# A change to a kernel

A Trainium2 kernel in raw Bass. Each change is traced through the code before it is run; then its result is given, and at the end why.

## The kernel

This version passes the check below. Parts that the changes do not touch are left out, as marked.

~~~python
from contextlib import ExitStack
import concourse.bass as bass
from concourse import mybir
F32 = mybir.dt.float32
BF16 = mybir.dt.bfloat16
F16 = mybir.dt.float16
I32 = mybir.dt.int32
ALU = mybir.AluOpType
ACT = mybir.ActivationFunctionType
AX_X = mybir.AxisListType.X
# ... lines 11 to 16 stand in the diff
SG = 4
DW = 3
CHUNK_W = 16
HBATCH = 4
HTILE = 4
# ... lines 22 to 28 left out
SETW = 33
def ceil_div(a, b):
    return (a + b - 1) // b
def gnn_program(nc, x, src, dst, typ, rel, msg_w, msg_b, upd_w, upd_b, gate_w, gate_b,
                W1l, b1l, W1r, W2l, b2l, W2r, out):
    N, D = x.shape
    E = src.shape[0]
    NREL = rel.shape[0]
    C = D // 4
    DH = D // P
    assert D == 256
    NB = ceil_div(N, P)
# ... lines 41 to 43 left out
    EFULL = E // P
    EREM = E - EFULL * P
    NG = ceil_div(NCH, GC)
    EB = ceil_div(NG * GC, P)
    RK = next(k for k in range(ceil_div(NREL, P), NREL + 1) if NREL % k == 0)
    RP = NREL // RK
# ... lines 50 to 55 left out
    SGC = SG * GC
    SGW = 8 * ceil_div(int(SGC * P * N / E) + 24, 8)
# ... lines 58 to 64 stand in the diff
    SLOPE = GC * P * N / E
    SLACK = ceil_div(3 * int(E ** 0.5) * N, E)
# ... lines 67 to 73 stand in the diff
    table_rel = nc.dram_tensor("table_relations", (NREL, RW), F32, kind="Internal").ap()
    counts = nc.dram_tensor("edge_counts", (WD * DW, P, NB, SGW), BF16, kind="Internal").ap()
    tables = [nc.dram_tensor(f"table_h{k}", (N, D), F32, kind="Internal").ap() for k in (1, 2, 3)]
    with ExitStack() as ctx:
        def sem(name):
            return ctx.enter_context(nc.semaphore(name))
        def sb(name, shape, dt=F32, scope=None):
            return (scope or ctx).enter_context(nc.sbuf_tensor(name, shape, dt))
        bank = [ctx.enter_context(nc.psum_tensor(f"bank{i}", [P, 512], F32)) for i in range(8)]
# ... lines 83 to 85 left out
        agg = arena[:, 0:DH * AGGW].rearrange("p (h n) -> p h n", h=DH)
# ... lines 87 to 89 left out
        row_w = {"block_rows": max(NB * TW, sum(pass0_w.values())), "rel_parts": RK * 3 * RW // 2, "seg_row": AGGW}
# ... lines 91 to 93 left out
        def lent_rows(name, rows=P, widths=pass0_w):
            at = sum(w for n, w in list(widths.items())[:list(widths).index(name)])
            return rows_arena[0:rows, at:at + widths[name]]
        type_idx = sb("type_idx", [P, EB * P], I32)
        src_idx = sb("src_idx", [P, EB * P], I32)
        dst_f = sb("dst_f", [P, EB * P])
        dst_local = sb("dst_local", [P, NG * GC])
        base0 = sb("base0", [P, NG])
        base_cur = sb("base_cur", [P, NG])
        base_int = sb("base_int", [1, NG], I32)
        base_step = sb("base_step", [P, 1])
# ... lines 105 to 111 stand in the diff
        ddst = sb("ddst", [P, NB])
        s_sum = sb("s_sum", [P, NB])
# ... lines 114 to 124 left out
        seg_row = lent_rows("seg_row", SETW, row_w)
        pick = sb("pick", [SETW, 2], F32, pass0)
        setup = ExitStack()
        def lent(name, rows=P):
            at = sum(w for n, w in list(arena_w.items())[:list(arena_w).index(name)])
# ... lines 130 to 231 left out
        with nc.Block() as block:
# ... lines 233 to 252 left out
            def _(act):
# ... lines 254 to 273 left out
                for i, n in enumerate(w_order):
                    act.wait_ge(s_wT, i + 1)
                    ps = turned_bank[:, :]
# ... lines 277 to 289 left out
            def _(pool):
                done = [0]
                def step(ins):
                    done[0] += 1
                    ins.then_inc(s_pool, 1)
                    pool.wait_ge(s_pool, done[0])
                pool.memset(x_rows[:, NB - 1, :], 0.0).then_inc(s_x_pad, 1)
                step(pool.memset(ident[:], 0.0))
                step(pool.affine_select(out=ident[:], in_=ident[:], compare_op=ALU.not_equal, fill=1.0,
                                        base=0, pattern=[[-1, P]], channel_multiplier=1))
                pool.memset(ones[:], 1.0).then_inc(s_const, 1)
                pool.iota(iota_b[:], pattern=[[1, P]], base=0, channel_multiplier=0,
# ... lines 302 to 308 stand in the diff
                pool.iota(least[:, 0, :], pattern=[[1, NG]], base=0, channel_multiplier=0,
                          allow_small_or_imprecise_dtypes=True).then_inc(s_const, 1)
                pool.wait_ge(s_w, 16 * n_w_dmas)
                for a, n in enumerate(("msg", "upd")):
# ... lines 313 to 319 left out
                    pool.sem_inc(s_K, 1)
# ... lines 321 to 351 left out
            def _(dve):
                done = [0]
                def step(ins):
                    done[0] += 1
                    ins.then_inc(s_v, 1)
                    dve.wait_ge(s_v, done[0])
# ... lines 358 to 375 left out
                def window_base():
# ... lines 377 to 380 left out
                    dve.sem_inc(s_first_cp, 1)
                    step(dve.tensor_scalar(least[:, 1, :], least[:, 0, :], SLOPE, -float(SLACK), ALU.mult, ALU.add))
                    step(dve.tensor_scalar(least[:, 2, :], least[:, 1, :], 2.0 * SLACK, None, ALU.add))
                    step(dve.tensor_tensor(least[:, 0, :], base0[0:1, :], least[:, 1, :], ALU.is_lt))
                    step(dve.tensor_tensor(least[:, 1, :], base0[0:1, :], least[:, 2, :], ALU.is_gt))
# ... lines 386 to 400 stand in the diff
                    step(dve.scalar_tensor_tensor(out=src_dst_key[:], in0=idx_f[:, 1, C0:C0 + NDP], scalar=float(CHUNK_W),
                                                  in1=from_first, op0=ALU.mult, op1=ALU.add))
# ... lines 403 to 520 left out
        def pass0_tiles():
            return (lent_rows("types_i", RP).bitcast(I32).rearrange("p (r e) -> p r e", r=TYPES),
                    lent_rows("types_h", RP).bitcast(F16).rearrange("p (r e) -> p r e", r=2),
                    lent_rows("type_hot", RP).bitcast(BF16).rearrange("p (r k e) -> p r k e", r=2, k=RK),
                    lent_rows("msg").rearrange("p (r c f) -> p r c f", r=2, c=GC))
        def edge_pass(k):
# ... lines 527 to 530 left out
            with ExitStack() as tmp, ExitStack() as rctx:
                def lsem(name):
                    return rctx.enter_context(nc.semaphore(f"{name}_{k}"))
# ... lines 534 to 538 left out
                s_hot_d = lsem("s_hotd")
                s_seg = lsem("s_seg")
                s_add = lsem("s_add")
                s_free = lsem("s_free")
# ... lines 543 to 568 left out
                with nc.Fori(0, rounds) as _round:
                    with nc.Block() as block:
# ... lines 571 to 615 left out
                        def _(dve):
                            dve.tensor_tensor(dst_local[:, :].rearrange("p (g c) -> p g c", c=GC),
                                              dst_f[:, 0:NG * GC].rearrange("p (g c) -> p g c", c=GC),
                                              base_cur[:, :].unsqueeze(2).to_broadcast([P, NG, GC]),
                                              ALU.subtract).then_inc(s_base, 1)
                            dve.tensor_copy(base_int[:, :], base_cur[0:1, :]).then_inc(s_base, 1)
                            if first:
                                dve.memset(types_i, 0).then_inc(s_init, 1)
                                dve.memset(msg, 0.0).then_inc(s_base, 1)
                                dve.wait_ge(s_base, 3)
                                dve.memset(msg[:, :, :, D + SETW - 1], 1.0).then_inc(s_base, 1)
                            dve.wait_ge(s_base, 4 if first else 2)
                            def type_hots(g):
                                dve.wait_ge(s_types_h, g + 1)
# ... lines 630 to 635 left out
                            def window_hots(g):
# ... lines 637 to 643 stand in the diff
                            def messages(g):
                                dve.wait_ge(s_rows[g % ring], rows_full(g))
                                if g >= 2:
                                    dve.wait_ge(s_seg, g - 1)
# ... lines 648 to 652 left out
                                dve.wait_ge(s_msg, GC * g + chunks_of(g))
                                dve.sem_inc(s_free, 1)
                            def add_window(g):
                                dve.wait_ge(s_seg, g + 1)
                                if g >= 1:
                                    dve.wait_ge(s_add, g)
                                at = dve.value_load(base_int[0:1, g:g + 1], min_val=0, max_val=N - 1)
                                ps = seg_bank[g % 2][:, 0:DH * WINDOW].rearrange("p (h w) -> p h w", h=DH)
                                if first:
                                    dst_row = seg_row[:, bass.ds(at, WINDOW)]
                                    dve.tensor_tensor(dst_row, dst_row,
                                                      seg_bank[g % 2][0:SETW, DH * WINDOW:(DH + 1) * WINDOW], ALU.add)
                                dst_cols = agg[:, :, bass.ds(at, WINDOW)]
                                dve.tensor_tensor(dst_cols, dst_cols, ps, ALU.add).then_inc(s_add, 1)
# ... lines 667 to 763 left out
        def node_stage(k):
# ... lines 765 to 768 left out
            with ExitStack() as tmp:
                def lsem(name):
                    stage_sems.append(tmp.enter_context(nc.semaphore(f"{name}_n{k}")))
                    return stage_sems[-1]
# ... lines 773 to 847 left out
                        def step(ins):
                            track(ins)
                            dve.wait_ge(s_c, done[0])
# ... lines 851 to 871 left out
                                step(dve.scalar_tensor_tensor(out=vec[:, b % 2, :], in0=bias["msg"][:, :],
                                                              scalar=s_sum[:, b:b + 1], in1=ps,
                                                              op0=ALU.mult, op1=ALU.add))
# ... lines 875 to 983 left out
        def one_round_layer(k):
            first, final = k == 0, k == 3
            norm = first or final
            ring = RING0 if first else RING
# ... lines 988 to 992 left out
            groups = NG if first else G0
# ... lines 994 to 1012 stand in the diff
                return P if order[j] < NFULL else NREM
            def counts_at(slot):
# ... lines 1015 to 1018 left out
            assert all(a + 2 < t for a, t in zip(split_slot, split_step))
# ... lines 1020 to 1025 stand in the diff
            with ExitStack() as tmp:
                layer_sems = []
# ... lines 1028 to 1048 stand in the diff
                    s_types = [lsem(f"s_types{i}") for i in range(TYPES)]
                    s_types_h, s_type_hot, s_rel_mm, s_msg = (lsem(n) for n in ("s_typesh", "s_typehot", "s_relmm", "s_msg"))
# ... lines 1051 to 1054 left out
                    s_count_out = [lsem(f"s_count_out{i}") for i in range(COUNT_BUFS)]
                    s_rdeg, s_ddst, s_vT, s_vT_cp, s_o = (
# ... lines 1057 to 1062 stand in the diff
                    hT = sb(f"fhT{k}", [P, 2, D], F32, tmp)
                    parts = (lent_rows("parts", P, split_w).bitcast(BF16)
# ... lines 1065 to 1068 left out
                    s_batch = [lsem(f"s_batch{i}") for i in range(2)]
                    s_tile = [lsem(f"s_tile{i}") for i in range(ATILES)]
# ... lines 1071 to 1077 stand in the diff
                def node_tile(j):
                    return work[:, j % WORK, :]
                def tile_of(u):
# ... lines 1081 to 1084 left out
                with nc.Block() as block:
                    @block.gpsimd
# ... lines 1087 to 1093 stand in the diff
                                    out=rows[:, g % ring, c, :], out_offset=None, in_=table[:, :],
                                    in_offset=bass.IndirectOffsetOnAxis(ap=src_idx[:, col:col + 1], axis=0),
                                ).then_inc(s_rows[g % ring], 16)
                            for i, c in enumerate(pool_rel(g)):
# ... lines 1098 to 1101 left out
                                ).then_inc(s_rows[g % ring], 16)
                    @block.sync
                    def _(sp):
# ... lines 1105 to 1114 stand in the diff
                            n, b = rows_of(j), order[j]
                            sp.dma_start(h_in[0:n, j % HB, :], table[b * P:b * P + n, :]).then_inc(s_h[j % HB], 16)
# ... lines 1117 to 1186 left out
                    @block.scalar
                    def _(act):
# ... lines 1189 to 1199 stand in the diff
                                    if s == split_slot[i]:
                                        act.wait_ge(s_batch[i % 2], 16 * sum(batch_dmas(q) for q in range(i % 2, i + 1, 2)))
                                        act.copy(parts[:, b:b + n, 0, :], half).then_inc(s_part1, 1)
                                    if s == split_slot[i] + 1:
                                        act.wait_ge(s_rest, i + 1)
                                        act.copy(parts[:, b:b + n, 1, :], half).then_inc(s_part2, 1)
                                for j in at(s, -1):
# ... lines 1207 to 1209 left out
                                    act.copy(hT[:, j % 2, :], bank[6][:, 0:D]).then_inc(s_hT_cp, 1)
                            if first:
# ... lines 1212 to 1214 left out
                                for b in at(s, 3):
# ... lines 1216 to 1218 left out
                                    act.copy(vT[:, b % 2, :], bank[7][:, 0:D]).then_inc(s_vT_cp, 1)
# ... lines 1220 to 1223 left out
                            else:
                                for b in at(s, 1):
                                    act.wait_ge(s_y, b + 1)
                                    act.activation(node_tile(b), node_tile(b), ACT.Relu).then_inc(s_ready, 1)
                    @block.vector
                    def _(dve):
                        done = [0]
                        def track(ins):
                            done[0] += 1
                            ins.then_inc(s_c, 1)
                        def step(ins):
                            track(ins)
                            dve.wait_ge(s_c, done[0])
# ... lines 1237 to 1267 stand in the diff
                            if g >= 2:
                                dve.wait_ge(s_seg, g - 1)
                            for c in range(chunks_of(g)):
# ... lines 1271 to 1276 left out
                                dve.tensor_tensor(msg[:, g % 2, c, 0:D + 1], relation,
# ... lines 1278 to 1295 stand in the diff
                            dve.tensor_scalar(lo_hot[:, i % 2, :], iota_b[:, :], src_lo[:, i:i + 1], None, ALU.is_equal)
                            dve.tensor_scalar(key_hot[:, i % 2, :], iota_key[:, :], src_dst_key[:, i:i + 1], None,
                                              ALU.is_equal).then_inc(s_count_hot, 1)
                        def count_add(i):
# ... lines 1300 to 1306 left out
                            at_col = dve.value_load(chunk_at[0:1, i:i + 1], min_val=0, max_val=SGW - CHUNK_W)
# ... lines 1308 to 1315 left out
                        def split_rest(i):
# ... lines 1317 to 1319 left out
                            dve.tensor_tensor(half, half, parts[:, b:b + n, 0, :], ALU.subtract).then_inc(s_rest, 1)
                        def split_last(i):
# ... lines 1322 to 1324 left out
                            dve.tensor_tensor(parts[:, b:b + n, 2, :], h_batch[:, i % 2, 0:n, :],
# ... lines 1326 to 1332 stand in the diff
                                for h in range(DH):
                                    cols = agg[:, h, bass.ds(at_col, SGW)]
# ... lines 1335 to 1337 left out
                            dve.sem_inc(s_dense_added, 1)
# ... lines 1339 to 1343 left out
                        def clear(b):
                            dve.memset(agg[:, :, b * P:(b + 1) * P], 0.0)
                        def take(b):
                            dve.wait_ge(s_a, b + 1)
                            ps = sum_bank[b % 2][:, 0:D]
                            if first:
                                dve.wait_ge(s_ddst, b + 1)
                                dve.wait_ge(s_work[b % WORK], 16 * (b // WORK + 1))
                                if b >= 2:
                                    dve.wait_ge(s_vT, b - 1)
                                step(dve.scalar_tensor_tensor(out=vec[:, b % 2, :], in0=bias["msg"][:, :],
                                                              scalar=s_sum[:, b:b + 1], in1=ps,
                                                              op0=ALU.mult, op1=ALU.add))
                                dve.scalar_tensor_tensor(out=vec[:, b % 2, :], in0=vec[:, b % 2, :],
                                                         scalar=ddst[:, b:b + 1], in1=node_tile(b),
                                                         op0=ALU.mult, op1=ALU.add).then_inc(s_take, 1)
# ... lines 1360 to 1377 left out
                        def give(b):
# ... lines 1379 to 1381 left out
                            dve.sem_inc(s_y, 1)
# ... lines 1383 to 1388 left out
                        def normalise(b):
                            dve.wait_ge(s_std, b + 1)
                            dve.tensor_scalar(node_tile(b), node_tile(b), mv[:, b, 0:1], rstd[:, 1, b:b + 1],
                                              ALU.subtract, ALU.mult).then_inc(s_ready, 1)
                        if first:
                            for g in range(min(2, NG)):
                                type_hots(g)
                            for i in counts_at(0):
# ... lines 1397 to 1405 stand in the diff
                                if s + 2 < NG:
# ... lines 1407 to 1409 left out
                                for i in counts_at(s):
# ... lines 1411 to 1418 stand in the diff
                                for i in range(len(batches_h)):
                                    if split_slot[i] + 1 == s:
# ... lines 1421 to 1428 stand in the diff
                                for b in at(s, 2):
# ... lines 1430 to 1445 left out
                    def _(pe):
                        def relations(g):
                            pe.wait_ge(s_type_hot, g + 1)
                            for c in range(chunks_of(g)):
# ... lines 1450 to 1452 left out
                                if r >= 2:
                                    before, chunk = made[r - 2]
# ... lines 1455 to 1486 stand in the diff
                                pe.wait_ge(s_counted, i)
                            for h, (lo, hi) in enumerate(halves):
# ... lines 1489 to 1516 left out
                        def z_product(j):
                            pe.wait_ge(s_hT_cp, j + 1)
                            if j >= 1:
                                pe.wait_ge(s_take, j)
                            for h in range(DH):
                                last = pe.matmul(bank[7][:, 0:D], hT[:, j % 2, h * P:(h + 1) * P], wT[Wr][:, h, :],
                                                 start=(h == 0), stop=(h == DH - 1))
# ... lines 1524 to 1538 stand in the diff
                                pe.wait_ge(s_take, before)
                            for h in range(DH):
                                last = pe.matmul(sum_bank[j % 2][:, 0:D], agg[:, h, b * P:(b + 1) * P],
                                                 wT[Wl][:, h, :], start=(h == 0), stop=(h == DH - 1))
                            last.then_inc(s_a, 1)
                        def turn(b):
                            pe.wait_ge(s_take, b + 1)
# ... lines 1546 to 1559 left out
                        for s in range(slots):
                            if first:
                                if s < NG:
# ... lines 1563 to 1568 stand in the diff
                                    product(b)
                                for b in at(s, 3):
                                    turn(b)
# ... lines 1572 to 1581 stand in the diff
                                    if unit_slot[u] == s:
# ... lines 1583 to 1599 left out
def kernel(**inputs):
# ... lines 1601 to 1606 left out
    for name in _INS:
        a = _np.ascontiguousarray(inputs[name])
        arrays[f"in_{name}_dram"] = a
        args.append(nc.dram_tensor(f"in_{name}_dram", a.shape, _mybir.dt.from_np(a.dtype), kind="ExternalInput").ap())
# ... lines 1611 to 1614 left out
~~~

## The check

Each version is built for the chip and then run in the instruction-level simulator with its race detector on. The run must end, and the outputs must be finite and agree with the reference within bounds. A version can fail by a data race, a semaphore race, a deadlock, NaN or inf, wrong values, a read of memory that it has not written, or a refusal by the build. The simulator fills memory that was never written with NaN and refuses most reads of bytes that still belong to an earlier tile. The race detector takes semaphore waits and drains, with what follows from them, as order. Queue order serves between TensorE's matmuls and transposes, except in the row-tile case below; on another engine it does not order a compute instruction's write after an earlier compute instruction's read, whatever the distance. It also counts as data races, when nothing orders them, two engines on one PSUM bank and 32-partition quadrant, reads included; two matmuls from different row tiles of one tiling mode into one bank and quadrant; and two Pool instructions in which different Q7 cores both read or both write the same 16 partitions, the cores being counted from each operand's start partition. A wait on an engine's compute instruction covers its earlier compute instructions. Most reads of SBUF or PSUM bytes last written under another tensor's name are refused, padding included.

## Change 1, to the kernel above

~~~diff
--- before.py
+++ after.py
@@ -11,6 +11,8 @@
 P = 128
 WINDOW = 48
 GC = 4
+GW = 3
+WIDE = 128
 TYPES = 3
 POOL_REL = ((0, 1),)
 RING0, RING = 4, 4
@@ -58,7 +60,7 @@
     HH = ceil_div(NB, 2)
     TPW = ceil_div(NB, HTILE)
     assert G0 > 0 and DW * SGW <= 512 and HH * CHUNK_W <= 512 and NG + NDP <= 508
-    AGGW = NB * P + max(WINDOW, SGW)
+    AGGW = NB * P + max(WINDOW, WIDE, SGW)
     TW = D + 4
     RW = D + 2
     assert N < PAD_DST and EB <= 8 and NB <= 128
@@ -67,7 +69,7 @@
     def first_dst_at_least(g):
         return int(SLOPE * g - SLACK) - 1
     def dst_below(g):
-        return int(SLOPE * g + SLACK) + 2 + WINDOW
+        return int(SLOPE * g + SLACK) + 2 + WIDE
     def chunks_of(g):
         return min(GC, NCH - GC * g)
     table0 = nc.dram_tensor("table_scaled_x", (N, TW), F32, kind="Internal").ap()
@@ -105,7 +107,7 @@
         rounds_int = sb("rounds_int", [1, 1], I32)
         ident = sb("ident", [P, P])
         ones = sb("ones", [P, P])
-        iota_w = sb("iota_w", [P, WINDOW])
+        iota_w = sb("iota_w", [P, WIDE])
         wT = {n: sb(f"wT_{n}", [P, DH, D]) for n in ("msg", "upd", "W1l", "W1r", "W2l", "W2r")}
         bias = {n: sb(f"bias_{n}", [P, D]) for n in ("msg", "upd", "b1l", "b2l")}
         rdeg = sb("rdeg", [P, NB])
@@ -302,7 +304,7 @@
                           allow_small_or_imprecise_dtypes=True).then_inc(s_const, 1)
                 pool.iota(iota_key_f, pattern=[[1, NB * CHUNK_W]], base=0, channel_multiplier=0,
                           allow_small_or_imprecise_dtypes=True).then_inc(s_const, 1)
-                pool.iota(iota_w[:], pattern=[[1, WINDOW]], base=0, channel_multiplier=0,
+                pool.iota(iota_w[:], pattern=[[1, WIDE]], base=0, channel_multiplier=0,
                           allow_small_or_imprecise_dtypes=True).then_inc(s_const, 1)
                 pool.iota(type_id[:], pattern=[[RP, RK]], base=0, channel_multiplier=1,
                           allow_small_or_imprecise_dtypes=True).then_inc(s_const, 1)
@@ -386,15 +388,20 @@
                     step(dve.tensor_tensor(least[:, 0, :], least[:, 0, :], least[:, 1, :], ALU.add))
                     step(dve.tensor_reduce(small[0:1, 3:4], least[:, 0, :], AX_X, ALU.add))
                     local = dst_local[:, :]
-                    step(dve.tensor_tensor(local.rearrange("p (g c) -> p g c", c=GC),
-                                           dst_f[:, 0:NG * GC].rearrange("p (g c) -> p g c", c=GC),
-                                           base0[:, :].unsqueeze(2).to_broadcast([P, NG, GC]), ALU.subtract))
+                    for g0, n in ((0, NG // GW * GW), (NG // GW * GW, NG % GW)):
+                        if n:
+                            per = min(n, GW)
+                            span = slice(g0 * GC, (g0 + n) * GC)
+                            step(dve.tensor_tensor(local[:, span].rearrange("p (w c) -> p w c", c=per * GC),
+                                                   dst_f[:, span].rearrange("p (w c) -> p w c", c=per * GC),
+                                                   base0[:, g0:g0 + n:per].unsqueeze(2)
+                                                   .to_broadcast([P, n // per, per * GC]), ALU.subtract))
                     real = [(P, 0, EFULL)] + ([(EREM, EFULL, EFULL + 1)] if EREM else [])
                     for rows, c0, c1 in real:
                         if c1 > c0:
                             dve.tensor_scalar(outside[0:rows, 0, c0:c1], local[0:rows, c0:c1], 0.0, None, ALU.is_lt)
                             step(dve.tensor_scalar(outside[0:rows, 1, c0:c1], local[0:rows, c0:c1],
-                                                   float(WINDOW - 1), None, ALU.is_gt))
+                                                   float(WIDE - 1), None, ALU.is_gt))
                     step(dve.tensor_reduce(small[:, 0:1], outside[:, :, :].rearrange("p a c -> p (a c)"), AX_X, ALU.add))
                     from_first = outside[:, 0, 0:NDP]
                     step(dve.tensor_tensor(from_first, dst_f[:, C0:C0 + NDP], chunk_first[:], ALU.subtract))
@@ -637,7 +644,7 @@
                                 if g >= 2:
                                     dve.wait_ge(s_seg, g - 1)
                                 dve.tensor_tensor(hot[:, g % 2, :, :],
-                                                  iota_w[:, :].unsqueeze(1).to_broadcast([P, GC, WINDOW]),
+                                                  iota_w[:, 0:WINDOW].unsqueeze(1).to_broadcast([P, GC, WINDOW]),
                                                   dst_local[:, g * GC:(g + 1) * GC].unsqueeze(2)
                                                   .to_broadcast([P, GC, WINDOW]),
                                                   ALU.is_equal).then_inc(s_hot_d, 1)
@@ -994,19 +1001,25 @@
             units = 0 if first else WD * NB
             unit_slot = [3 + u * (groups - 3 - EARLY) // units for u in range(units)]
             added_slot = [unit_slot[NB * (w + 1) - 1] for w in range(0 if first else WD)]
-            last_group, last_dense = [], []
+            windows = ceil_div(groups, GW)
+            def last_quad(w):
+                return min(groups, GW * (w + 1)) - 1
+            TURN = 2 if first else 1
+            def turned_at(slot):
+                return [w for w in range(windows) if last_quad(w) + TURN == slot]
+            last_window, last_dense = [], []
             for b in range(NB):
-                last_group.append(max([g for g in range(groups) if first_dst_at_least(g) < P * (b + 1)
-                                       and (first or dst_below(g) > P * b)], default=-1))
+                last_window.append(max([w for w in range(windows) if first_dst_at_least(GW * w) < P * (b + 1)
+                                        and (first or dst_below(GW * w) > P * b)], default=-1))
                 last_dense.append(max([w for w in range(len(added_slot)) if
                                        first_dst_at_least(G0 + SG * DW * w) < P * (b + 1)], default=-1))
-            ready = [max(last_group[b] + 2, added_slot[last_dense[b]] + 1 if last_dense[b] >= 0 else 0) for b in range(NB)]
+            ready = [max(last_quad(last_window[b]) + TURN + 1 if last_window[b] >= 0 else 0, added_slot[last_dense[b]] + 1 if last_dense[b] >= 0 else 0) for b in range(NB)]
             order = sorted(range(NB), key=lambda b: (ready[b], b))
             start = []
             for j, b in enumerate(order):
                 start.append(max([ready[b]] + ([start[j - 1] + 1 + first] if j else []) +
                                  ([start[j - WORK] + 10] if j >= WORK and norm else [])))
-            slots = max(start[-1] + 8, groups + 2)
+            slots = max(start[-1] + 8, groups + TURN)
             def at(slot, after):
                 return [j for j in range(NB) if start[j] + after == slot]
             def rows_of(j):
@@ -1020,6 +1033,8 @@
             batches_h = [(b, min(HBATCH, NB - b)) for b in range(0, NB, HBATCH)]
             def pool_rel(g):
                 return [c for c in POOL_REL[g % len(POOL_REL)] if c < chunks_of(g)] if first else []
+            def made_edges(g):
+                return min(E, (GC * g + len(pool_rel(g))) * P), min(E, (GC * g + chunks_of(g)) * P)
             made = [(g, c) for g in range(NG) for c in range(chunks_of(g)) if c not in pool_rel(g)] if first else []
             def products(g):
                 return sum(chunks_of(i) - len(pool_rel(i)) for i in range(g))
@@ -1028,21 +1043,33 @@
                 def lsem(name):
                     layer_sems.append(tmp.enter_context(nc.semaphore(f"{name}_f{k}")))
                     return layer_sems[-1]
-                hot = sb(f"fhot{k}", [P, 2, GC, WINDOW], F32, tmp)
                 stats = sb(f"fstats{k}", [P, 2, 6], F32, tmp)
                 mv = sb(f"fmv{k}", [P, NB, 2], F32, tmp)
                 rstd = sb(f"frstd{k}", [P, 2, NB], F32, tmp)
                 work = sb(f"work{k}", [P, WORK, D], F32, tmp)
                 s_rows = [lsem(f"s_rows{i}") for i in range(ring)]
-                s_start, s_hot_d, s_seg, s_add, s_free = (lsem(n) for n in ("s_start", "s_hotd", "s_seg", "s_add", "s_free"))
+                s_start, s_hot_d, s_seg, s_add, s_free, s_evac, s_turned = (
+                    lsem(n) for n in ("s_start", "s_hotd", "s_seg", "s_add", "s_free", "s_evac", "s_turned"))
+                window_sum = dst_f[:, 0:2 * (D + 2)].rearrange("p (r f) -> p r f", r=2)
                 s_c, s_a, s_take, s_y, s_var, s_std, s_ready = (
                     lsem(n) for n in ("s_c", "s_a", "s_take", "s_y", "s_var", "s_std", "s_ready"))
                 s_work = [lsem(f"s_work{i}") for i in range(WORK)] if norm else []
                 s_store = [lsem(f"s_store{i}") for i in range(WORK)]
                 if first:
-                    rows = lent_rows("rows").rearrange("p (r c f) -> p r c f", r=ring, c=GC)
-                    rel_rows = lent_rows("rel_rows").rearrange("p (r c f) -> p r c f", r=ring, c=max(map(len, POOL_REL)))
-                    types_i, types_h, type_hot, msg = pass0_tiles()
+                    made_w = max(GC - len(i) for i in POOL_REL) * P
+                    fast_w = {"rows": ring * GC * TW, "rel_rows": ring * max(map(len, POOL_REL)) * RW,
+                              "msg": 2 * GC * (D + 2), "hot": 2 * GC * WIDE, "types_i": TYPES * made_w,
+                              "types_h": made_w, "type_hot": RK * made_w}
+                    assert sum(fast_w.values()) <= row_w["block_rows"]
+                    rows = lent_rows("rows", P, fast_w).rearrange("p (r c f) -> p r c f", r=ring, c=GC)
+                    rel_rows = (lent_rows("rel_rows", P, fast_w)
+                                .rearrange("p (r c f) -> p r c f", r=ring, c=max(map(len, POOL_REL))))
+                    msg = lent_rows("msg", P, fast_w).rearrange("p (r c f) -> p r c f", r=2, c=GC)
+                    hot = lent_rows("hot", P, fast_w).rearrange("p (r c w) -> p r c w", r=2, c=GC)
+                    types_i = lent_rows("types_i", RP, fast_w).bitcast(I32).rearrange("p (r e) -> p r e", r=TYPES)
+                    types_h = lent_rows("types_h", RP, fast_w).bitcast(F16).rearrange("p (r e) -> p r e", r=2)
+                    type_hot = (lent_rows("type_hot", RP, fast_w).bitcast(BF16)
+                                .rearrange("p (r k e) -> p r k e", r=2, k=RK))
                     vec = sb("fvec", [P, 2, D], F32, tmp)
                     vT = sb("fvT", [P, 2, D], F32, tmp)
                     degs = sb("fdegs", [P, NB], F32, tmp)
@@ -1057,6 +1084,7 @@
                         lsem(n) for n in ("s_rdeg", "s_ddst", "s_vT", "s_vTcp", "s_o"))
                 else:
                     rows = sb(f"frows{k}", [P, ring, GC, width], F32, tmp)
+                    hot = sb(f"fhot{k}", [P, 2, GC, WIDE], F32, tmp)
                     Wr, bl = ("W1r", "b1l") if k == 1 else ("W2r", "b2l")
                     HB = 2
                     h_in = sb(f"fh_in{k}", [P, HB, D], F32, tmp)
@@ -1071,7 +1099,9 @@
                     s_hT, s_hT_cp, s_z = (lsem(n) for n in ("s_hT", "s_hTcp", "s_z"))
                     s_part1, s_rest, s_part2, s_parts, s_tile_used, s_dense_added = (
                         lsem(n) for n in ("s_part1", "s_rest", "s_part2", "s_parts", "s_tile_used", "s_dense_added"))
-                seg_bank = [bank[4], bank[5]]
+                seg_bank = [bank[4], bank[4]] if first else [bank[4], bank[5]]
+                turned = bank[5][:, 0:3 * P] if first else bank[6][:, D:D + 2 * P]
+                sum_cols = D + 2 if first else D
                 sum_bank = [bank[6], bank[6]] if first else [bank[0], bank[1]]
                 def rows_full(g):
                     return 16 * sum(chunks_of(i) + len(pool_rel(i)) for i in range(g % ring, g + 1, ring))
@@ -1087,7 +1117,7 @@
                     def _(pool):
                         for g in range(groups):
                             if g >= ring:
-                                pool.wait_ge(s_free, g - ring + 1)
+                                pool.wait_ge(s_free if first else s_seg, g - ring + 1)
                             for c in range(chunks_of(g)):
                                 col = g * GC + c
                                 pool.indirect_dma_start(
@@ -1105,10 +1135,12 @@
                         def load_types(g):
                             if g >= TYPES:
                                 sp.wait_ge(s_types_h, g - TYPES + 1)
-                            n = min(GC * P, E - g * GC * P)
-                            sp.dma_start(types_i[:, g % TYPES, 0:n],
-                                         typ[g * GC * P:g * GC * P + n].rearrange("(a e) -> a e", a=1)
-                                         .to_broadcast([RP, n])).then_inc(s_types[g % TYPES], 16)
+                            lo, hi = made_edges(g)
+                            if lo == hi:
+                                return
+                            sp.dma_start(types_i[:, g % TYPES, 0:hi - lo],
+                                         typ[lo:hi].rearrange("(a e) -> a e", a=1)
+                                         .to_broadcast([RP, hi - lo])).then_inc(s_types[g % TYPES], 16)
                         def load_h(j):
                             if j >= HB:
                                 sp.wait_ge(s_hT, j - HB + 1)
@@ -1189,11 +1221,17 @@
                         for s in range(slots):
                             if first and s < NG:
                                 for g in ([0, 1, 2] if s == 0 else [s + 2]):
-                                    if g < NG:
+                                    if g < NG and made_edges(g)[0] < made_edges(g)[1]:
                                         act.wait_ge(s_types[g % TYPES], 16 * (g // TYPES + 1))
                                         if g >= 2:
                                             act.wait_ge(s_type_hot, g - 1)
                                         act.copy(types_h[:, g % 2, :], types_i[:, g % TYPES, :]).then_inc(s_types_h, 1)
+                            for w in turned_at(s + 1):
+                                act.wait_ge(s_seg, last_quad(w) + 1)
+                                if w >= 2:
+                                    act.wait_ge(s_turned, w - 1)
+                                act.copy(window_sum[:, w % 2, 0:sum_cols],
+                                         seg_bank[w % 2][:, 0:sum_cols]).then_inc(s_evac, 1)
                             if not first:
                                 for i, (b, n) in enumerate(batches_h):
                                     half = h_batch[:, i % 2, 0:n, :]
@@ -1237,31 +1275,31 @@
                         if first:
                             dve.memset(types_i, 0)
                             step(dve.memset(msg, 0.0))
-                            step(dve.memset(msg[:, :, :, D + SETW - 1], 1.0))
+                            step(dve.memset(msg[:, :, :, D + 1], 1.0))
                             dve.memset(work[:], 0.0).then_inc(s_start, 1)
                         else:
                             step(dve.memset(h_in[:], 0.0))
                             step(dve.memset(h_batch, 0.0))
                             dve.memset(work[:], 0.0).then_inc(s_start, 1)
                         def type_hots(g):
-                            lo, hi = len(pool_rel(g)) * P, chunks_of(g) * P
-                            dve.wait_ge(s_types_h, g + 1)
+                            n = (chunks_of(g) - len(pool_rel(g))) * P
                             if g >= 2:
                                 dve.wait_ge(s_rel_mm, products(g - 1))
-                            if lo == hi:
+                            if n == 0:
                                 dve.sem_inc(s_type_hot, 1)
                                 return
+                            dve.wait_ge(s_types_h, g + 1)
                             for kk in range(RK):
-                                last = dve.tensor_scalar(type_hot[:, g % 2, kk, lo:hi], types_h[:, g % 2, lo:hi],
+                                last = dve.tensor_scalar(type_hot[:, g % 2, kk, 0:n], types_h[:, g % 2, 0:n],
                                                          type_id[:, kk:kk + 1], None, ALU.is_equal)
                             last.then_inc(s_type_hot, 1)
                         def window_hots(g):
                             if g >= 2:
                                 dve.wait_ge(s_seg, g - 1)
                             dve.tensor_tensor(hot[:, g % 2, :, :],
-                                              iota_w[:, :].unsqueeze(1).to_broadcast([P, GC, WINDOW]),
+                                              iota_w[:, :].unsqueeze(1).to_broadcast([P, GC, WIDE]),
                                               dst_local[:, g * GC:(g + 1) * GC].unsqueeze(2)
-                                              .to_broadcast([P, GC, WINDOW]),
+                                              .to_broadcast([P, GC, WIDE]),
                                               ALU.is_equal).then_inc(s_hot_d, 1)
                         def messages(g):
                             dve.wait_ge(s_rows[g % ring], rows_full(g))
@@ -1278,18 +1316,19 @@
                                                   rows[:, g % ring, c, 0:D + 1], ALU.mult).then_inc(s_msg, 1)
                             dve.wait_ge(s_msg, GC * g + chunks_of(g))
                             dve.sem_inc(s_free, 1)
-                        def add_window(g):
-                            at_col = dve.value_load(base_int[0:1, g:g + 1], min_val=0, max_val=N - 1)
-                            dve.wait_ge(s_seg, g + 1)
-                            if g >= 1:
-                                dve.wait_ge(s_add, g)
-                            ps = seg_bank[g % 2][:, 0:DH * WINDOW].rearrange("p (h w) -> p h w", h=DH)
+                        def add_window(w):
+                            at_col = dve.value_load(base_int[0:1, GW * w:GW * w + 1], min_val=0, max_val=N - 1)
+                            dve.wait_ge(s_turned, w + 1)
+                            if w >= 1:
+                                dve.wait_ge(s_add, w)
                             if first:
-                                dst_row = seg_row[:, bass.ds(at_col, WINDOW)]
-                                dve.tensor_tensor(dst_row, dst_row,
-                                                  seg_bank[g % 2][0:SETW, DH * WINDOW:(DH + 1) * WINDOW], ALU.add)
-                            dst_cols = agg[:, :, bass.ds(at_col, WINDOW)]
-                            dve.tensor_tensor(dst_cols, dst_cols, ps, ALU.add).then_inc(s_add, 1)
+                                dst_row = seg_row[0:2, bass.ds(at_col, WIDE)]
+                                dve.tensor_tensor(dst_row, dst_row, turned[0:2, DH * P:(DH + 1) * P], ALU.add)
+                            dst_cols = agg[:, :, bass.ds(at_col, WIDE)]
+                            dve.tensor_tensor(dst_cols, dst_cols,
+                                              turned[:, 0:DH * P].rearrange("p (h w) -> p h w", h=DH),
+                                              ALU.add).then_inc(s_add, 1)
+                            windows_now[0] = w + 1
                         def count_hots(i):
                             if i >= 2:
                                 dve.wait_ge(s_count, i - 1)
@@ -1326,7 +1365,8 @@
                                               parts[:, b:b + n, 1, :], ALU.subtract).then_inc(s_parts, 1)
                         def add_dense(w):
                             dve.wait_ge(s_tile_used, (w + 1) * TPW)
-                            dve.wait_ge(s_add, min(s_now[0], groups))
+                            if windows_now[0]:
+                                dve.wait_ge(s_add, windows_now[0])
                             for q in range(DW):
                                 g = G0 + SG * (DW * w + q)
                                 at_col = dve.value_load(base_int[0:1, g:g + 1], min_val=0, max_val=N - 1)
@@ -1397,9 +1437,8 @@
                                 count_hots(i)
                         else:
                             window_hots(0)
-                        s_now = [0]
+                        windows_now = [0]
                         for s in range(slots):
-                            s_now[0] = s + 1
                             if first:
                                 if s < NG:
                                     messages(s)
@@ -1411,8 +1450,8 @@
                                     count_add(i)
                                 for i in counts_at(s + 1):
                                     count_hots(i)
-                                if 1 <= s <= NG:
-                                    add_window(s - 1)
+                                for w in turned_at(s):
+                                    add_window(w)
                             else:
                                 if s + 1 < groups:
                                     window_hots(s + 1)
@@ -1421,8 +1460,8 @@
                                         split_rest(i)
                                     if split_slot[i] + 2 == s:
                                         split_last(i)
-                                if s < groups:
-                                    add_window(s)
+                                for w in turned_at(s):
+                                    add_window(w)
                                 if s in added_slot:
                                     add_dense(added_slot.index(s))
                             if first:
@@ -1455,32 +1494,40 @@
                                     pe.wait_ge(s_msg, GC * before + chunk + 1)
                                 for kk in range(RK):
                                     for part in range(3):
+                                        at = (c - len(pool_rel(g))) * P
                                         last = pe.matmul(bank[r % 2][:, 0:D + 1],
-                                                         type_hot[:, g % 2, kk, c * P:(c + 1) * P],
+                                                         type_hot[:, g % 2, kk, at:at + P],
                                                          rel_parts[:, kk, part, 0:D + 1],
                                                          start=(kk == 0 and part == 0),
                                                          stop=(kk == RK - 1 and part == 2))
                                 last.then_inc(s_rel_mm, 1)
                         def sums(g):
-                            n = chunks_of(g)
+                            n, w = chunks_of(g), g // GW
                             pe.wait_ge(s_hot_d, g + 1)
-                            if g >= 2:
-                                pe.wait_ge(s_add, g - 1)
+                            free_of = w if first else w - 1
+                            if g % GW == 0 and free_of >= 1:
+                                pe.wait_ge(s_evac, free_of)
                             if first:
                                 pe.wait_ge(s_msg, GC * g + n)
                             else:
                                 pe.wait_ge(s_rows[g % ring], rows_full(g))
                             data = msg[:, g % 2] if first else rows[:, g % ring]
-                            for h in range(DH + first):
-                                lo, hi = (h * P, (h + 1) * P) if h < DH else (D, D + SETW)
-                                for c in range(n):
-                                    last = pe.matmul(seg_bank[g % 2][0:hi - lo, h * WINDOW:(h + 1) * WINDOW],
-                                                     data[:, c, lo:hi], hot[:, g % 2, c, :],
-                                                     start=(c == 0), stop=(c == n - 1))
+                            for c in range(n):
+                                last = pe.matmul(seg_bank[w % 2][:, 0:sum_cols], hot[:, g % 2, c, :],
+                                                 data[:, c, 0:sum_cols], start=(g % GW == 0 and c == 0),
+                                                 stop=(g == last_quad(w) and c == n - 1))
                             last.then_inc(s_seg, 1)
-                        def free(g):
-                            pe.wait_ge(s_seg, g + 1)
-                            pe.sem_inc(s_free, 1)
+                        def turn_window(w):
+                            pe.wait_ge(s_evac, w + 1)
+                            if w >= 1:
+                                pe.wait_ge(s_add, w)
+                            for h in range(DH):
+                                last = pe.transpose(turned[:, h * P:(h + 1) * P],
+                                                    window_sum[:, w % 2, h * P:(h + 1) * P], ident[:])
+                            if first:
+                                last = pe.transpose(turned[0:2, DH * P:(DH + 1) * P],
+                                                    window_sum[:, w % 2, D:D + 2], ident[:])
+                            last.then_inc(s_turned, 1)
                         def count_product(i):
                             pe.wait_ge(s_count_hot, i + 1)
                             if i:
@@ -1524,15 +1571,15 @@
                             last.then_inc(s_z, 1)
                         def product(j):
                             b = order[j]
-                            if last_group[b] >= 0:
-                                pe.wait_ge(s_add, last_group[b] + 1)
+                            if last_window[b] >= 0:
+                                pe.wait_ge(s_add, last_window[b] + 1)
                             if last_dense[b] >= 0:
                                 pe.wait_ge(s_dense_added, last_dense[b] + 1)
                             if first:
                                 if j >= 1:
                                     pe.wait_ge(s_rdeg, j)
                                     pe.wait_ge(s_take, j)
-                                pe.matmul(bank[6][:, D:D + 2], seg_row[:, b * P:(b + 1) * P], pick[:, :],
+                                pe.matmul(bank[6][:, D:D + 2], seg_row[0:2, b * P:(b + 1) * P], ident[0:2, 0:2],
                                           start=True, stop=True)
                             before = j if first else j - 1
                             if before >= 1:
@@ -1563,6 +1610,8 @@
                                     relations(s)
                                     for i in counts_at(s):
                                         count_product(i)
+                                for w in turned_at(s):
+                                    turn_window(w)
                                 if 1 <= s <= NG:
                                     sums(s - 1)
                                 for b in at(s, 0):
@@ -1572,10 +1621,10 @@
                                 for b in at(s, 4):
                                     update(b)
                             else:
-                                if 1 <= s <= groups:
-                                    free(s - 1)
                                 for j in at(s, -1):
                                     z_turn(j)
+                                for w in turned_at(s):
+                                    turn_window(w)
                                 if s < groups:
                                     sums(s)
                                 for u in range(units):
~~~

### Trace

1. The hunks, in order.
- Constants: GW = 3 and WIDE = 128.
- AGGW and `dst_below` use WIDE; `iota_w` and its iota become 128 wide.
- `window_base`: `dst_local` is taken relative to the first base of each three groups; the outside test uses WIDE - 1.
- `edge_pass` takes `iota_w[:, 0:WINDOW]`.
- Schedule: `last_quad`, TURN, `turned_at`, `last_window`, `ready`, `slots`.
- Allocation: `fast_w` views in the rows arena, `hot`, `window_sum` on `dst_f`, semaphores `s_evac` and `s_turned`.
- PSUM: the first layer has seg in bank 4 and `turned` in bank 5. Later layers have seg in banks 4 and 5, and `turned = bank[6][:, D:D + 2 * P]`.
- Pool waits `s_seg` in later layers; SP and ACT load only the types that PE uses.
- ACT gains the evacuation copies, and DVE `add_window(w)` now reads `turned`.
- PE: `sums` accumulates over three groups, `turn_window` is new, `free` is gone, and `product` picks with `ident[0:2, 0:2]`.

2. Base and window arithmetic. With NG = 7, the loop gives (0, 6) with per = 3, so `base0[:, 0:6:3]` has 2 entries for 6 groups. It then gives (6, 1) with per = 1. `add_window(w)` loads `base_int[..., GW * w]`, the same group's base: 0, 3, 6. The column slice reaches at most N - 1 + 128, and AGGW reserves at least NB*P + 128. This closes. `edge_pass` rebuilds `dst_local` from per-group `base_cur`, so it keeps its own meaning.

3. First-layer arena. In fp32 columns: rows 4*4*260 = 4160, rel_rows 4*2*258 = 2064, msg 2064, hot 2*4*128 = 1024, types_i 3*256 = 768, types_h 256, type_hot 256*RK. The total is 10336 + 256*RK, and the assert guards it. `types_h` bitcast to F16 gives 512 = 2 x 256 elements, and `type_hot` gives 2 x RK x 256. The shapes agree.

4. Type loads. Pool produces chunks 0 and 1, PE chunks 2 and 3. `made_edges(g)` starts at (4g+2)*128, and `at = (c - 2) * P` gives 0 and 128. Could a skipped load break a count? Skipping needs lo == hi, which happens only when the group lacks chunk 2, so only in the last group. `load_types`, ACT and `type_hots` then skip together, and `dve.sem_inc(s_type_hot, 1)` still counts. This closes.

5. Count row. msg column D+1 is 1.0 and column D carries the gate sum, since the product writes 0:D+1. The transpose of `window_sum[:, w % 2, D:D + 2]` puts them in rows 0 and 1 of `turned[0:2, 256:384]`, and `ident[0:2, 0:2]` returns them as two columns. The operands are SBUF to PSUM on PE, and DVE takes one PSUM input per addition. Legal.

6. Accumulation. In window 0, groups 0, 1 and 2 write all 258 (or 256) columns; start is set only at g = 0, c = 0. The Trainium skill's PSUM page says a start flag clears the bits of the whole bank over the written quadrants; no other open group is printed in bank 4 or 5 here. Reuse in the first layer: g = 3 has w = 1 and waits `s_evac >= 1`. In later layers, g = 6 has w = 2 and waits `s_evac >= 1`, which covers window 0 in the same bank. Closed.

7. `window_sum`. Slot w % 2 is written by ACT after `s_turned >= w - 1`, meaning window w-2 has been transposed. PE waits `s_evac >= w + 1`. The `dst_f` reads in `window_base` come before this layer. The width 516 must fit EB*P; E is not printed, so this stays unsettled without evidence against it.

8. Deadlock? First layer, window 0: `sums(2)` is in PE slot 3, ACT evacuates where `turned_at(4)` holds, slot 3, and the turn is in slot 4, before `sums(3)`. Later layers: `sums(2)` is in PE slot 2, the evacuation in ACT slot 2, the turn in slot 3. The last window turns at groups - 1 + TURN, below `slots = max(..., groups + TURN)`. No cycle appears. `add_dense` waits `windows_now[0]`, additions already issued on DVE. Closed.

9. `turned` in the first layer. Bank 5 is written by PE and read by DVE. `turn_window(w)` waits `s_add >= w`, and DVE waits `s_turned >= w + 1`. The last DVE read carries the increment, and a wait covers the earlier row addition. Bank 6 there holds the sums and the degree pair, not `turned`. Closed.

10. `turned` in later layers sits in bank 6, columns 256 to 511. Who else uses bank 6? ACT has `act.copy(hT[:, j % 2, :], bank[6][:, 0:D]).then_inc(s_hT_cp, 1)`, the evacuation of `z_turn(j)`, for `j in at(s, -1)`. So the two halves of one bank serve two PE-to-reader pairs, both on all 128 partitions. The PSUM page counts any two engines in one bank and quadrant as a collision, whatever the columns.

11. Do the two pairs overlap in slots? For a block with no dense part, `ready = last_quad(w) + TURN + 1`, so with TURN = 1 and w = 0 it is 2 + 2 = 4. `start[0] = ready[order[0]]` exactly, so `z_turn(0)` is in slot 3, and `turned_at(3)` is window 0. For w = 1 it is ready 7, z slot 6, turn slot 6. A cropped last window gives ready groups + 1, with both in slot `groups`. The coincidence is built in for the first block ready from windows alone.

12. Order in that slot. PE issues `z_turn(j)`, then `turn_window(w)`. The latter waits only `s_evac >= w + 1` and `s_add >= w`. ACT raised `s_evac` to w+1 in its slot t - 1, since it tests `turned_at(s + 1)`; the hT copy of `z_turn(j)` is in slot t, later in ACT's order. `s_add >= w` comes from `add_window(w-1)`, whose wait on `s_turned` concerns an earlier turn. Could hidden lines of `z_turn` or ACT help? Anything inside `z_turn(j)` runs before ACT can copy its result, and `turn_window` is printed whole, without `s_hT_cp`. A wait before ACT's copy could order it only through something after `turn_window`; those lines are unchanged and the new semaphore is not in them. So the PE write to bank 6 and the ACT read of bank 6 are unordered.

13. The other side. DVE's `add_window(w)` reads bank 6 after `s_turned`, while ACT copies hT from the same bank; neither waits for the other. `z_turn` in slot t + 1 precedes the `product` that waits `s_add`, so it can also write bank 6 under DVE's read; its full body is left out, so this instance rests on step 12's certain one.

14. Weighing. The first layer's counts, banks and shapes close, so the failure should come in the layer k = 1. The unordered bank 6 accesses are met on every schedule the detector sees once a block's z slot equals a turn slot. The remaining doubt is the unprinted sizes: G0 and N decide whether the earliest block carries a dense part. The forecast is a data race as a PSUM bank conflict in bank 6.

Verdict before the run: it fails with a data race (chance of passing: 8 in 100).

### Result

The version failed with a data race.

~~~text
PsumBankConflict: PSUM bank conflict (core 0): Activation READ(bank6) and the earlier PE WRITE(bank6) both use PSUM bank 6, partitions 0-31, and nothing orders them: the earlier instruction is PE instruction #7273 and engine Activation is only synchronized with PE instructions through #7271.
Prior Instruction I-31819 :  PE Matmult out=[dt.float32@bank6_set+384:[[512, 128], [1, 128]]] in=[dt.float32@ident_set:[[128, 128], [1, 128]], dt.float32@dst_f_set+386:[[896, 128], [1, 128]]] start_tensor_calc=True stop_tensor_calc=True is_transpose=True tile_size=(128, 128) tile_position=(0, 0)  update:S[s_turned_f1]++1
Current Instruction I-29387 : ACT TensorCopy wait:S[s_hT_f1]>=1 out=[dt.float32@fhT1_set:[[512, 128], [1, 256]]] in=[dt.float32@bank6_set:[[512, 128], [1, 256]]]  update:S[s_hTcp_f1]++1
~~~

## Trying a fix

Steps 10 to 12 found this fault: PE's `s_turned_f1` write at bank6+384 is `turn_window(1)` (dst_f+386 is slot 1, second half), unordered with ACT's first `s_hTcp_f1` copy. The likeliest spare bank is 5: `turn_window` already waits out bank 4's evacuation before the next window's `sums`.

~~~diff
--- before.py
+++ after.py
@@ -1100,6 +1100,6 @@
                     s_part1, s_rest, s_part2, s_parts, s_tile_used, s_dense_added = (
                         lsem(n) for n in ("s_part1", "s_rest", "s_part2", "s_parts", "s_tile_used", "s_dense_added"))
-                seg_bank = [bank[4], bank[4]] if first else [bank[4], bank[5]]
-                turned = bank[5][:, 0:3 * P] if first else bank[6][:, D:D + 2 * P]
+                seg_bank = [bank[4], bank[4]]
+                turned = bank[5][:, 0:3 * P]
                 sum_cols = D + 2 if first else D
                 sum_bank = [bank[6], bank[6]] if first else [bank[0], bank[1]]
@@ -1505,7 +1505,6 @@
                             n, w = chunks_of(g), g // GW
                             pe.wait_ge(s_hot_d, g + 1)
-                            free_of = w if first else w - 1
-                            if g % GW == 0 and free_of >= 1:
-                                pe.wait_ge(s_evac, free_of)
+                            if g % GW == 0 and w >= 1:
+                                pe.wait_ge(s_evac, w)
                             if first:
                                 pe.wait_ge(s_msg, GC * g + n)
~~~

Bank 6 is left to the hT turns. Bank 5 passes between PE and DVE by `s_turned` and `s_add`; bank 4 between PE and ACT by `s_seg` and `s_evac`. The stricter wait adds no cycle, because `turn_window(w - 1)` precedes `sums(3w)` in PE's slot and already waits `s_evac >= w`. No memory is added. What remains is a fault in the later layers that the early stop hid, for example in left-out clears or in the final values. Chance of passing: 82 in 100.

The patched version passed the check.

The run bears out the cause: with `turned` in bank 5 in every layer, the patched version passed; it was not run on a chip. The patch cures the fault. It gives up the second `seg_bank` of the later layers; the stricter `s_evac` wait adds no order there. One reading goes too far: "PE's `s_turned_f1` write at bank6+384 is `turn_window(1)`". The offset 386 gives slot 1, so an odd window, not its number.

## Why change 1 failed

The deciding rule is the check's and the PSUM page's: two engines in one bank and quadrant conflict where nothing orders their accesses, whatever the columns. Before the change, the printed lines put only ACT's copy of the z transpose in bank 6 in later layers (the body of `z_turn` is left out); window sums were added straight from `seg_bank`. A chip could go wrong too, if the two accesses meet in time: the Trainium skill's PSUM page has `PSUM_COLLISION` and wrong reads for a TensorE write against a ScalarE read, disjoint columns included.

The trace in hindsight. Steps 10 to 12 decided it. The message fits step 11 with j = 0 and an odd window, so its w = 0 example is not the reported pair.

Step 7's doubt is settled: the row step of `dst_f_set` is 896, above 516. Step 14's open size question no longer matters, since the message shows a turn and the first hT copy unordered in layer k = 1; whether that block carries a dense part is not shown. Step 5's "carries the gate sum" rests on left-out lines. Step 13's pairs, DVE against ACT and `z_turn` against DVE, were not reported; the patched version has neither, because `turned` has left bank 6.

To carry over. When a change puts a new PSUM tile in the unused columns of a bank, list every engine that touches that bank and quadrant, and look for an order through semaphore waits or drains between each cross-engine pair of accesses, because disjoint columns do not separate them.
